# A change to a kernel

A Trainium2 kernel in Tile for eight cores. Each change is traced through the code before it is run; then its result is given, and at the end why.

## The inputs

From the reference program:

~~~python
kernel_name = 'mk_sandwich_d1_jaxref_r8_81556a'
~~~

The reference program's inputs, by name, type and shape, before any split over the cores:

~~~text
L0_attn_hidden_states: bfloat16 [8, 256, 512]
L0_attn_w_in: bfloat16 [1284, 512]
L0_attn_conv_w: bfloat16 [768, 4]
L0_attn_conv_b: bfloat16 [768]
L0_attn_A_log: bfloat16 [4]
L0_attn_D: bfloat16 [4]
L0_attn_dt_bias: bfloat16 [4]
L0_attn_w_out: bfloat16 [512, 512]
L0_attn_ln1_w: bfloat16 [512]
L0_attn_ln2_w: bfloat16 [512]
L0_attn_gate_w: bfloat16 [1792, 512]
L0_attn_up_w: bfloat16 [1792, 512]
L0_attn_down_w: bfloat16 [512, 1792]
L0_ffn_W_up: bfloat16 [512, 512]
L0_ffn_gate_w: bfloat16 [4, 512]
L0_ffn_expert_bias: bfloat16 [4]
L0_ffn_lora_A: bfloat16 [4, 8, 512]
L0_ffn_lora_B: bfloat16 [4, 512, 8]
~~~

## The kernel

This version passes the check below.

~~~python
import math
from contextlib import ExitStack
from concourse import mybir
from concourse.kernels.custom_comms.operand import get_peer_info
from concourse.libnrt import PhysicalAddress
from concourse.replica_groups import logical_to_physical_core_id
F32 = mybir.dt.float32
BF = mybir.dt.bfloat16
H16 = mybir.dt.float16
AF = mybir.ActivationFunctionType
OP = mybir.AluOpType
ET = mybir.EngineType
GROUPS = [list(range(8))]
EPS = 1e-5
DT_SCALE = 2.0 ** -8
Y_SCALE = 2.0 ** -7
O_SCALE = 2.0 ** -15
A_FLOOR = -30000.0
EPS_O = EPS * O_SCALE * O_SCALE
def input_shard_spec():
    a = ("core_a", "core_b", "hbm")
    return {
        "L0_attn_hidden_states": (a, None, None),
        "L0_attn_w_out": (a, None),
        "L0_attn_gate_w": (a, None),
        "L0_attn_up_w": (a, None),
        "L0_attn_down_w": (a, None),
        "L0_ffn_W_up": (a, None),
    }
def kernel(tc, ins, outs):
    nc = tc.nc
    V, S, T, G = nc.vector, nc.scalar, nc.tensor, nc.gpsimd
    A = lambda n: ins["L0_attn_" + n]
    F = lambda n: ins["L0_ffn_" + n]
    out = outs[0]
    fl = lambda t: t.rearrange("p h q -> p (h q)")
    def bcast(ap, n):
        return ap.unsqueeze(2).broadcast_to([ap.shape[0], ap.shape[1], n])
    def mid(ap, n):
        return ap.unsqueeze(1).broadcast_to([ap.shape[0], n, ap.shape[1]])
    with (
        tc.sbuf_pool(name="const", bufs=1) as cp,
        tc.sbuf_pool(name="work", bufs=2) as wp,
        tc.psum_pool(name="tp", bufs=2) as tpp,
        tc.psum_pool(name="mm", bufs=4) as mmp,
        tc.psum_pool(name="po", bufs=1) as pop,
        tc.manual_schedule(engines={ET.PE, ET.DVE, ET.Activation, ET.Pool, ET.SP}),
        ExitStack() as es,
    ):
        def ctile(shape, dt, name):
            return cp.tile(shape, dt, name=name, tag=name)
        def wtile(shape, dt, name):
            return wp.tile(shape, dt, name=name, tag=name)
        def mm():
            return mmp.tile([128, 512], F32, name="mm", tag="mm")
        def ob_psum(c):
            return pop.tile([128, 512], F32, name=f"po{c}", tag=f"po{c}")
        def mmb():
            return mmp.tile([128, 1024], BF, name="mm", tag="mm")
        def tp(dt):
            return tpp.tile([128, 512 if dt == F32 else 1024], dt, name="tp", tag="tp")
        x = ctile([128, 2, 512], BF, "x")
        wT = ctile([128, 4, 768], BF, "wT")
        zT = ctile([128, 4, 512], BF, "zT")
        mg = [ctile([128, 4, 224], BF, f"mg{m}") for m in range(2)]
        won = ctile([128, 512], BF, "won")
        dn = ctile([128, 896], BF, "dn")
        sm = ctile([40, 512], BF, "sm")
        lnv = ctile([8, 128], BF, "lnv")
        cwn = ctile([6, 128, 4], BF, "cwn")
        cbn = ctile([6, 128], BF, "cbn")
        vec4 = ctile([128, 4, 4], BF, "vec4")
        lbn = ctile([128, 4, 32], BF, "lbn")
        win = A("w_in")
        xin = A("hidden_states")[0, :, :]
        dsh = A("down_w")[:, :].rearrange("o (t c) -> t o c", t=2)
        L = nc.sync.dma_start
        for c in range(2):
            L(out=x[:, c, :], in_=xin[c * 128:(c + 1) * 128, :])
        S.dma_start(out=sm[0:4, :], in_=win[1280:1284, :])
        S.dma_start(out=vec4[:, 1, :], in_=A("A_log")[:].partition_broadcast(128))
        nc.sync.dma_start_transpose(out=wT[:], in_=win[512:1280, :])
        nc.sync.dma_start_transpose(out=zT[:], in_=win[0:512, :])
        nc.sync.dma_start_transpose(out=mg[0][:], in_=A("gate_w")[:, :])
        nc.sync.dma_start_transpose(out=mg[1][:], in_=A("up_w")[:, :])
        L(out=dn[0:64], in_=dsh[0])
        L(out=dn[64:128], in_=dsh[1])
        L(out=vec4[:, 2, :], in_=A("D")[:].partition_broadcast(128))
        idb = ctile([128, 128], BF, "idb")
        idh = ctile([128, 128], H16, "idh")
        m1 = ctile([128, 128], BF, "m1")
        ones = ctile([128, 256], BF, "ones")
        half = ctile([128, 1], F32, "half")
        mhalf = ctile([128, 2], F32, "mhalf")
        epsx = ctile([128, 2], F32, "epsx")
        epso = ctile([128, 1], F32, "epso")
        e4 = ctile([128, 4], F32, "e4")
        two4 = ctile([128, 4], F32, "two4")
        xp = ctile([128, 6, 259], H16, "xp")
        warm = ctile([128, 1], F32, "warm")
        def diag(t, val):
            G.memset(t[:], 0.0)
            G.affine_select(out=t[:], in_=t[:], compare_op=OP.not_equal, fill=val, base=0, pattern=[[-1, 128]], channel_multiplier=1)
        V.memset(ones[:], 1.0)
        V.memset(warm[:], 1.0)
        V.memset(mhalf[:], -0.5)
        V.memset(half[:], 0.5)
        V.memset(two4[:], 2.0)
        V.memset(epsx[:, 0:1], EPS * O_SCALE ** -2)
        V.memset(epsx[:, 1:2], EPS * EPS)
        V.memset(epso[:], EPS_O)
        V.memset(e4[:], math.e)
        V.memset(xp[:, :, 0:3], 0.0)
        G.dma_start(out=lnv[0:4, :], in_=A("ln1_w")[:].rearrange("(a p) -> a p", p=128))
        G.dma_start(out=cwn[:], in_=A("conv_w")[:, :].rearrange("(a p) k -> a p k", p=128))
        G.dma_start(out=vec4[:, 0, :], in_=A("dt_bias")[:].partition_broadcast(128))
        diag(idb, 1.0)
        diag(idh, 1.0)
        G.dma_start(out=won[0:64, :], in_=A("w_out")[:, :])
        G.dma_start(out=won[64:128, :], in_=F("W_up")[:, :])
        G.dma_start(out=cbn[:], in_=A("conv_b")[:].rearrange("(a p) -> a p", p=128))
        G.dma_start(out=lnv[4:8, :], in_=A("ln2_w")[:].rearrange("(a p) -> a p", p=128))
        S.activation(warm[:], warm[:], AF.Sqrt)
        pos = [ob_psum(0), ob_psum(1)]
        def warmup(n):
            for i in range(n):
                T.matmul(pos[i % 2][:, i // 2 % 2 * 256:i // 2 % 2 * 256 + 256], lhsT=ones[:, 0:128], rhs=ones[:, 0:256], start=i < 4, stop=True, skip_group_check=True)
        def rstd(dst, src):
            G.tensor_tensor(out=dst, in0=src, in1=mhalf[:, 0:src.shape[1]], op=OP.pow)
        warmup(14)
        woT = ctile([128, 8, 4, 64], BF, "woT")
        wuT = ctile([128, 8, 4, 64], BF, "wuT")
        guT = [ctile([128, 4, 8, 224], BF, f"guT{m}") for m in range(2)]
        dT = [ctile([128, 8, 7, 64], BF, f"dT{t}") for t in range(2)]
        allo = [ctile([128, 8, 512], BF, f"allo{c}") for c in range(2)]
        def send(n, o, i, pat):
            inc = cc.remote_dma_broadcast_einops(o[:], i[:], remote_sem=cc.sems[n], repeat=pat)
            return lambda: cc.wait_inc(cc.sems[n], inc, acquire=[o[:]])
        xm = ctile([128, 2, 512], H16, "xm")
        h1n = ctile([128, 2, 512], H16, "h1n")
        hT = ctile([128, 4, 256], H16, "hT")
        lnT = ctile([128, 8], F32, "lnT")
        cwT = ctile([128, 6, 4], F32, "cwT")
        cbT = ctile([128, 6], F32, "cbT")
        sT = ctile([128, 4, 40], BF, "sT")
        av = ctile([128, 4], F32, "av")
        al4 = ctile([128, 4], F32, "al4")
        mvx = [ctile([128, 2], F32, f"mvx{c}") for c in range(2)]
        vex = [ctile([128, 1], F32, f"vex{c}") for c in range(2)]
        sdx = [ctile([128, 2], F32, f"sdx{c}") for c in range(2)]
        nmx = [ctile([128, 1], F32, f"nmx{c}") for c in range(2)]
        rsx = [ctile([128, 2], F32, f"rsx{c}") for c in range(2)]
        st = [wtile([128, 6], F32, "bst") for c in range(2)]
        def sqrt_x(c, n):
            S.activation(sdx[c][:, n:n + 1], mvx[c][:, 1:2], AF.Sqrt, bias=epsx[:, n:n + 1], scale=1.0 + EPS if n else O_SCALE ** -2)
        V.bn_stats(out=st[0][:], in_=x[:, 0, :])
        V.bn_aggr(out=mvx[0][:], in_=st[0][:])
        sqrt_x(0, 1)
        V.bn_stats(out=st[1][:], in_=x[:, 1, :])
        V.reciprocal(out=rsx[0][:, 1:2], in_=sdx[0][:, 1:2])
        V.bn_aggr(out=mvx[1][:], in_=st[1][:])
        sqrt_x(1, 1)
        sqrt_x(0, 0)
        sqrt_x(1, 0)
        S.activation(warm[:], warm[:], AF.Softplus)
        G.tensor_copy(al4[:], vec4[:, 1, :])
        G.tensor_tensor(out=av[:], in0=e4[:], in1=al4[:], op=OP.pow)
        p = mmb()
        T.transpose(p[:, 0:4], lnv[0:4, :], idb[0:4, 0:4])
        for k in range(4):
            T.transpose(p[:, 16 + k * 6:16 + (k + 1) * 6], cwn[:, :, k], idb[0:6, 0:6])
        p2 = mmb()
        for k in range(4):
            T.transpose(p2[:, k * 4:(k + 1) * 4], sm[0:4, k * 128:(k + 1) * 128], idb[0:4, 0:4])
        warmup(3)
        def h1n_e(c):
            V.tensor_scalar(out=h1n[:, c, :], in0=x[:, c, :], scalar1=mvx[c][:, 0:1], scalar2=rsx[c][:, 1:2], op0=OP.subtract, op1=OP.mult)
        h1n_e(0)
        V.tensor_copy(lnT[:, 0:4], p[:, 0:4])
        V.reciprocal(out=rsx[1][:, 1:2], in_=sdx[1][:, 1:2])
        V.tensor_copy(cwT[:].rearrange("p b k -> p k b"), p[:, 16:40].rearrange("p (k b) -> p k b", k=4))
        h1n_e(1)
        V.tensor_copy(sT[:, :, 0:4], p2[:, 0:16].rearrange("p (k f) -> p k f", k=4))
        cdg = ctile([128, 4, 4, 128], BF, "cdg")
        def conv_diag(b0):
            G.affine_select(
                out=cdg[:, b0:b0 + 2].rearrange("p b k m -> p (b k) m"),
                in_=bcast(cwT[:, b0:b0 + 2].rearrange("p b k -> p (b k)"), 128),
                compare_op=OP.is_equal, fill=0.0, base=0, pattern=[[0, 8], [-1, 128]], channel_multiplier=1)
        conv_diag(0)
        G.memset(m1[:], 1.0)
        G.affine_select(out=m1[:], in_=m1[:], compare_op=OP.is_gt, fill=0.0, base=0, pattern=[[-1, 128]], channel_multiplier=1)
        for c in range(2):
            ph = tp(H16)
            for k in range(4):
                T.transpose(ph[:, k * 128:(k + 1) * 128], h1n[:, c, k * 128:(k + 1) * 128], idh[:])
            V.tensor_tensor(
                out=hT[:, :, c * 128:(c + 1) * 128],
                in0=ph[:, 0:512].rearrange("p (k t) -> p k t", k=4),
                in1=bcast(lnT[:, 0:4], 128), op=OP.mult)
        warmup(6)
        pd = mm()
        for c in range(2):
            for k in range(4):
                T.matmul(pd[:, c * 4:c * 4 + 4], lhsT=hT[:, k, c * 128:(c + 1) * 128], rhs=sT[:, k, 0:4], start=k == 0, stop=k == 3)
        u = ctile([128, 8], F32, "u")
        dt = ctile([128, 8], F32, "dt")
        a = ctile([128, 8], F32, "a")
        ahb = ctile([128, 8], H16, "ahb")
        dts = ctile([128, 8], F32, "dts")
        by2 = lambda t: t.rearrange("p (c h) -> p c h", c=2)
        V.tensor_tensor(out=by2(u[:]), in0=by2(pd[:, 0:8]), in1=mid(vec4[:, 0, :], 2), op=OP.add)
        S.activation(dt[:], u[:], AF.Softplus)
        S.activation(warm[:], warm[:], AF.Exp)
        V.scalar_tensor_tensor(out=by2(a[:]), in0=by2(dt[:]), scalar=-1.0, in1=mid(av[:], 2), op0=OP.mult, op1=OP.mult)
        V.tensor_scalar(out=ahb[:], in0=a[:], scalar1=A_FLOOR, scalar2=None, op0=OP.max)
        V.tensor_scalar(out=dts[:], in0=dt[:], scalar1=DT_SCALE, scalar2=None, op0=OP.mult)
        for c in range(2):
            V.reciprocal(out=rsx[c][:, 0:1], in_=sdx[c][:, 0:1])
            V.scalar_tensor_tensor(out=nmx[c][:], in0=mvx[c][:, 0:1], scalar=-1.0, in1=rsx[c][:, 0:1], op0=OP.mult, op1=OP.mult)
        rhi = ctile([128, 8, 128], H16, "rhi")
        for c in range(2):
            h4 = slice(c * 4, c * 4 + 4)
            G.affine_select(out=rhi[:, h4], in_=bcast(ahb[:, h4], 128), compare_op=OP.is_ge, fill=0.0, base=0, pattern=[[0, 4], [1, 128]], channel_multiplier=-1)
        def wi(b, k):
            return zT[:, k, b * 128:(b + 1) * 128] if b < 4 else wT[:, k, (b - 4) * 128:(b - 3) * 128]
        def inproj(b0):
            pz = mm()
            for j in range(2):
                for k in range(4):
                    T.matmul(pz[:, j * 256:(j + 1) * 256], lhsT=wi(b0 + j, k), rhs=hT[:, k, :], start=k == 0, stop=k == 3)
            return pz
        def xp_e(pz, b0, eng):
            eng(xp[:, b0:b0 + 2, 3:259], pz[:].rearrange("p (j t) -> p j t", j=2))
        mwo = ctile([128, 4, 64], BF, "mwo")
        mwu = ctile([128, 4, 64], BF, "mwu")
        md = [ctile([128, 7, 64], BF, f"md{t}") for t in range(2)]
        pz8 = inproj(8)
        pz4 = inproj(4)
        conv_diag(2)
        G.dma_start(out=lbn[:], in_=F("lora_B")[:, :, :].rearrange("e (p a) r -> p e (a r)", p=128))
        G.dma_start(out=sm[4:8, :], in_=F("gate_w")[:, :])
        G.dma_start(out=sm[8:40, :], in_=F("lora_A")[:, :, :].rearrange("e r h -> (e r) h"))
        G.dma_start(out=vec4[:, 3, :], in_=F("expert_bias")[:].partition_broadcast(128))
        cc = es.enter_context(tc.collective(
            replica_groups=GROUPS, shared_outs=[woT[:], wuT[:], guT[0][:], guT[1][:], dT[0][:], dT[1][:], allo[0][:], allo[1][:]], sems=11))
        edt = ctile([128, 2, 4, 128], F32, "edt")
        ebc = ctile([128, 4, 128], F32, "ebc")
        wdec = ctile([128, 4], F32, "wdec")
        cva = ctile([128, 2, 256], F32, "cva")
        def cva_e(k):
            for j in range(2):
                b = 4 + j
                if k == 0:
                    V.tensor_scalar(out=cva[:, j], in0=xp[:, b, 0:256], scalar1=cwT[:, b, 0:1], scalar2=None, op0=OP.mult)
                    continue
                V.scalar_tensor_tensor(out=cva[:, j], in0=xp[:, b, k:k + 256], scalar=cwT[:, b, k:k + 1], in1=cva[:, j], op0=OP.mult, op1=OP.add)
        def decay(c):
            pD = mm()
            T.matmul(pD[:], lhsT=m1[:], rhs=fl(rhi[:, c * 4:c * 4 + 4]), start=True, stop=True)
            S.activation(fl(edt[:, c]), pD[:], AF.Exp)
        def mask(c):
            G.affine_select(out=edt[:, c], in_=edt[:, c], compare_op=OP.is_ge, fill=0.0, base=0, pattern=[[0, 4], [1, 128]], channel_multiplier=-1)
        xp_e(pz8, 4, V.tensor_copy)
        xp_e(pz4, 0, V.tensor_copy)
        cva_e(0)
        decay(0)
        pz6 = inproj(6)
        xp_e(pz6, 2, V.tensor_copy)
        cva_e(1)
        decay(1)
        pC = mm()
        T.matmul(pC[:], lhsT=ones[:, 0:128], rhs=fl(rhi[:, 4:8]), start=True, stop=True)
        S.activation(fl(ebc[:]), pC[:], AF.Exp)
        pw = mm()
        T.matmul(pw[:, 0:4], lhsT=m1[:], rhs=ahb[:, 0:4], start=True, stop=True)
        S.activation(wdec[:], pw[:, 0:4], AF.Exp)
        S.activation(warm[:], warm[:], AF.Silu)
        pwo = tp(BF)
        for k in range(4):
            T.transpose(pwo[:, k * 128:(k + 1) * 128], won[:, k * 128:(k + 1) * 128], idb[:])
        T.transpose(pwo[:, 512:520], lnv[:], idb[0:8, 0:8])
        T.transpose(pwo[:, 520:526], cbn[:], idb[0:6, 0:6])
        pv = pwo[:, 0:512].rearrange("p (k m c) -> p k m c", k=4, m=2)
        V.tensor_copy(mwo[:], pv[:, :, 0, :])
        V.tensor_copy(cbT[:], pwo[:, 520:526])
        waits = [send(0, woT, mwo, "R p k c -> S p R k c")]
        for m in range(2):
            waits.append(send(1 + m, guT[m], mg[m], "R p k c -> S p k R c"))
        mask(0)
        mask(1)
        cva_e(2)
        cva_e(3)
        V.tensor_tensor(out=edt[:, 0], in0=edt[:, 0], in1=bcast(dts[:, 0:4], 128), op=OP.mult)
        V.tensor_tensor(out=wdec[:], in0=wdec[:], in1=dts[:, 0:4], op=OP.mult)
        V.tensor_copy(mwu[:], pv[:, :, 1, :])
        V.tensor_copy(lnT[:, 4:8], pwo[:, 516:520])
        ddg = ctile([128, 4, 128], BF, "ddg")
        dsc = ctile([128, 4], F32, "dsc")
        V.tensor_scalar(out=dsc[:], in0=vec4[:, 2, :], scalar1=DT_SCALE, scalar2=None, op0=OP.mult)
        G.affine_select(out=ddg[:], in_=bcast(dsc[:], 128), compare_op=OP.is_equal, fill=0.0, base=0, pattern=[[0, 4], [-1, 128]], channel_multiplier=1)
        G.tensor_tensor(out=edt[:, 1], in0=edt[:, 1], in1=bcast(dts[:, 4:8], 128), op=OP.mult)
        lbc = ctile([128, 4, 4, 8], BF, "lbc")
        G.tensor_copy(lbc[:], lbn[:].rearrange("p e (a r) -> p a e r", a=4))
        xc = ctile([128, 6, 256], H16, "xc")
        def conv(b0):
            pz = mm()
            for j in range(2):
                b = b0 + j
                for k in range(4):
                    T.matmul(pz[:, j * 256:(j + 1) * 256], lhsT=cdg[:, b, k, :], rhs=xp[:, b, k:k + 256], start=k == 0, stop=k == 3)
            for j in range(2):
                S.activation(xc[:, b0 + j, :], pz[:, j * 256:(j + 1) * 256], AF.Silu, bias=cbT[:, b0 + j:b0 + j + 1])
        tk = ctile([128, 3, 128], H16, "tk")
        sz = ctile([128, 4, 256], H16, "sz")
        y16 = ctile([128, 4, 256], H16, "y16")
        xs = ctile([128, 4, 128], H16, "xs")
        sts = ctile([128, 4, 128], H16, "sts")
        ce = ctile([128, 4, 128], H16, "ce")
        att = [ctile([128, 512], H16, f"att{c}") for c in range(2)]
        csl = [slice(c * 128, (c + 1) * 128) for c in range(2)]
        def att_mm(c):
            pa = mm()
            T.matmul(pa[:], lhsT=xc[:, 1, csl[c]], rhs=xc[:, 2:6, csl[c]], start=True, stop=True)
            return pa
        def att_e(c, pa, q=None):
            qs = slice(0, 512) if q is None else slice(q * 256, q * 256 + 256)
            V.tensor_tensor(out=att[c][:, qs], in0=pa[:, qs], in1=fl(edt[:, c])[:, qs], op=OP.mult)
        def z_mm(b0):
            pz = inproj(b0)
            S.activation(sz[:, b0:b0 + 2, :], pz[:].rearrange("p (j t) -> p j t", j=2), AF.Silu)
        def y_out(c, py, h0, n):
            V.scalar_tensor_tensor(out=y16[:, h0:h0 + n, csl[c]], in0=py[:, 0:n * 128].rearrange("p (h q) -> p h q", h=n), scalar=Y_SCALE, in1=sz[:, h0:h0 + n, csl[c]], op0=OP.mult, op1=OP.mult)
        def outproj_h0(c):
            po = pos[c]
            S.activation(po[:], x[:, c, :], AF.Identity, bias=nmx[c][:], scale=rsx[c][:, 0:1])
            return po
        def outproj(c, po, hs):
            for h in hs:
                T.matmul(po[:], lhsT=y16[:, h, csl[c]], rhs=woT[:, :, h, :], start=False, stop=h == 3, skip_group_check=True)
        lbT = ctile([32, 512], BF, "lbT")
        def small_weights_t():
            p, pb = tp(BF), tp(BF)
            for k in range(4):
                T.transpose(p[:, k * 40:(k + 1) * 40], sm[:, k * 128:(k + 1) * 128], idb[0:40, 0:40])
            for q in range(4):
                T.transpose(pb[0:32, q * 128:(q + 1) * 128], lbc[:, q].rearrange("p e r -> p (e r)"), idb[:])
            return p, pb
        def small_weights_e(p, pb):
            S.copy(sT[:, :, 4:40], p[:, 0:160].rearrange("p (k f) -> p k f", k=4)[:, :, 4:40])
            S.copy(lbT[:].rearrange("e (p a) -> e a p", a=4), pb[0:32, 0:512].rearrange("e (a p) -> e a p", a=4))
        conv(0)
        conv(2)
        for j in range(2):
            S.activation(xc[:, 4 + j, :], cva[:, j], AF.Silu, bias=cbT[:, 4 + j:5 + j])
        z_mm(0)
        ptk = tp(H16)
        T.transpose(ptk[:, 0:128], xc[:, 0, 0:128], idh[:])
        T.transpose(ptk[:, 128:256], xc[:, 0, 128:256], idh[:])
        T.transpose(ptk[:, 256:384], xc[:, 1, 0:128], idh[:])
        V.tensor_copy(tk[:], ptk[:, 0:384].rearrange("p (j t) -> p j t", j=3))
        for h in range(4):
            V.tensor_scalar(out=xs[:, h, :], in0=tk[:, 0, :], scalar1=wdec[:, h:h + 1], scalar2=None, op0=OP.mult)
        z_mm(2)
        pa0 = att_mm(0)
        att_e(0, pa0, 0)
        att_e(0, pa0, 1)
        ps = mm()
        T.matmul(ps[:], lhsT=tk[:, 2, :], rhs=fl(xs[:]), start=True, stop=True)
        pa1 = att_mm(1)
        S.copy(fl(sts[:]), ps[:])
        po0, po1 = outproj_h0(0), outproj_h0(1)
        for q in range(2):
            qs = slice(q * 256, q * 256 + 256)
            py0 = mm()
            T.matmul(py0[:, 0:256], lhsT=tk[:, 0, :], rhs=fl(ddg[:])[:, qs], start=True, stop=False)
            T.matmul(py0[:, 0:256], lhsT=tk[:, 0, :], rhs=att[0][:, qs], start=False, stop=True)
            y_out(0, py0, 2 * q, 2)
        att_e(1, pa1)
        V.tensor_tensor(out=ce[:], in0=xc[:, 2:6, 128:256], in1=ebc[:], op=OP.mult)
        small_t = small_weights_t()
        waits[0]()
        outproj(0, po0, range(4))
        small_weights_e(*small_t)
        py1 = mm()
        T.matmul(py1[:], lhsT=tk[:, 1, :], rhs=fl(ddg[:]), start=True, stop=False)
        T.matmul(py1[:], lhsT=tk[:, 1, :], rhs=att[1][:], start=False, stop=False)
        for h in range(4):
            T.matmul(py1[:, h * 128:(h + 1) * 128], lhsT=sts[:, h, :], rhs=ce[:, h, :], start=False, stop=h == 3)
        def rms_sq(c, po):
            sq = wtile([128, 512], F32, "sq")
            ss = wtile([128, 1], F32, "ss")
            S.activation(sq[:], po[:], AF.Square, scale=512.0 ** -0.5, accum_out=ss[:])
            r2 = wtile([128, 1], F32, "r2")
            ms = wtile([128, 1], F32, "ms")
            V.tensor_scalar(out=ms[:], in0=ss[:], scalar1=EPS_O, scalar2=None, op0=OP.add)
            rstd(r2[:], ms[:])
            return r2
        def rms_h2(po, r2):
            h2 = [wtile([128, 256], H16, f"h2{q}") for q in range(2)]
            for q in range(2):
                S.activation(h2[q][:], po[:, q * 256:(q + 1) * 256], AF.Copy, scale=r2[:])
            return h2
        def h2t(c, h2):
            ts = []
            for q in range(2):
                p = tp(H16)
                for k in range(2):
                    T.transpose(p[:, k * 128:(k + 1) * 128], h2[q][:, k * 128:(k + 1) * 128], idh[:])
                t = ctile([128, 2, 128], H16, f"h2T{c}{q}")
                V.tensor_tensor(out=t[:], in0=p[:, 0:256].rearrange("p (k t) -> p k t", k=2), in1=bcast(lnT[:, 4 + 2 * q:6 + 2 * q], 128), op=OP.mult)
                ts += [t[:, 0, :], t[:, 1, :]]
            return ts
        pdn = tp(BF)
        for j in range(7):
            T.transpose(pdn[:, j * 128:(j + 1) * 128], dn[:, j * 128:(j + 1) * 128], idb[:])
        r2_0 = rms_sq(0, po0)
        h2_0 = rms_h2(po0, r2_0)
        y_out(1, py1, 0, 4)
        pv = pdn[:, 0:896].rearrange("p (j t c) -> p j t c", j=7, t=2)
        V.tensor_copy(md[0][:], pv[:, :, 0, :])
        V.tensor_copy(md[1][:], pv[:, :, 1, :])
        outproj(1, po1, range(2))
        h2T = [h2t(0, h2_0), None]
        outproj(1, po1, range(2, 4))
        waits.append(send(3, dT[0], md[0], "R p j c -> S p R j c"))
        waits.append(send(4, dT[1], md[1], "R p j c -> S p R j c"))
        waits.append(send(5, wuT, mwu, "R p k c -> S p R k c"))
        for w in waits[1:]:
            w()
        def gu_mm(c, b0, n, m):
            gf = guT[m][:].rearrange("p k r c -> p k (r c)")
            pp = mm()
            for j in range(n):
                b = b0 + j
                for k in range(4):
                    T.matmul(pp[:, j * 128:(j + 1) * 128], lhsT=gf[:, k, b * 128:(b + 1) * 128], rhs=h2T[c][k], start=k == 0, stop=k == 3)
            return pp
        def gate_e(pg, n):
            sg = wp.tile([128, 512], BF, name="sg", tag="sg", bufs=4)
            S.activation(sg[:, 0:n * 128], pg[:, 0:n * 128], AF.Silu)
            return sg
        def act_e(sg, pu, n):
            act = wp.tile([128, 4, 128], BF, name="act", tag="act", bufs=5)
            V.scalar_tensor_tensor(out=act[:, 0:n, :].rearrange("p j t -> p (j t)"), in0=sg[:, 0:n * 128], scalar=O_SCALE, in1=pu[:, 0:n * 128], op0=OP.mult, op1=OP.mult)
            return act
        def dn_mm(c, act, b0, n, last):
            for j in range(n):
                t, b = divmod(b0 + j, 7)
                T.matmul(pos[c][:], lhsT=act[:, j, :], rhs=dT[t][:, :, b, :], start=False, stop=last and j == n - 1, skip_group_check=True)
        obs = [ctile([128, 512], BF, f"ob{c}") for c in range(2)]
        def inv_sd(var, eps, quick):
            r = wtile([128, 1], F32, "r1")
            sd = wtile([128, 1], F32, "ve1")
            if quick:
                S.activation(sd[:], var, AF.Sqrt, bias=eps)
            else:
                V.tensor_tensor(out=sd[:], in0=var, in1=eps, op=OP.add)
                rstd(r[:], sd[:])
            return r, sd
        class Last:
            def __init__(self, c, quick):
                self.c, self.quick, self.po = c, quick, pos[c]
            def stats(self):
                st = wtile([128, 6], F32, "bst")
                self.mv = wtile([128, 2], F32, "bmv")
                V.bn_stats(out=st[:], in_=self.po[:])
                V.bn_aggr(out=self.mv[:], in_=st[:])
                self.r, self.sd = inv_sd(self.mv[:, 1:2], epso[:], self.quick)
            def cov(self):
                junk = wtile([128, 512], F32, "junk")
                self.cv = wtile([128, 1], F32, "cov")
                V.scalar_tensor_tensor(out=junk[:], in0=self.po[:], scalar=2.0 / 512, in1=xm[:, self.c, :], op0=OP.mult, op1=OP.mult, accum_out=self.cv[:])
            def norm(self):
                if self.quick:
                    V.reciprocal(out=self.r[:], in_=self.sd[:])
                self.dd = [wtile([128, 256], H16, f"dd{q}") for q in range(2)]
                for q in range(2):
                    V.tensor_scalar(out=self.dd[q][:], in0=self.po[:, q * 256:(q + 1) * 256], scalar1=self.mv[:, 0:1], scalar2=self.r[:], op0=OP.subtract, op1=OP.mult)
            def var0(self):
                t1 = wtile([128, 1], F32, "t1")
                S.activation(t1[:], self.mv[:, 1:2], AF.Copy, scale=self.r[:])
                self.c0 = wtile([128, 1], F32, "c0")
                S.activation(self.c0[:], t1[:], AF.Identity, bias=vex[self.c][:], scale=self.r[:])
            def var(self):
                self.sd = wtile([128, 1], F32, "sd")
                if self.quick:
                    S.activation(self.sd[:], self.cv[:], AF.Sqrt, bias=self.c0[:], scale=self.r[:])
                else:
                    v1 = wtile([128, 1], F32, "v1")
                    V.scalar_tensor_tensor(out=v1[:], in0=self.cv[:], scalar=self.r[:], in1=self.c0[:], op0=OP.mult, op1=OP.add)
                    G.tensor_tensor(out=self.sd[:], in0=v1[:], in1=half[:], op=OP.pow)
            def x1(self):
                self.xn = wtile([128, 512], H16, "x1")
                for q in range(2):
                    qs = slice(q * 256, (q + 1) * 256)
                    G.tensor_tensor(out=self.xn[:, qs], in0=self.dd[q][:], in1=x[:, self.c, qs], op=OP.add)
            def logits(self):
                self.lg = wtile([128, 4], F32, "lg")
                V.scalar_tensor_tensor(out=self.lg[:], in0=vec4[:, 3, :], scalar=self.sd[:], in1=self.plt[:, 0:4], op0=OP.mult, op1=OP.add)
            def eps3(self):
                self.e3 = wtile([128, 1], F32, "e3")
                V.tensor_scalar(out=self.e3[:], in0=self.sd[:], scalar1=self.sd[:], scalar2=EPS, op0=OP.mult, op1=OP.mult)
            def pxo(self, k):
                return self.pxt[k // 2][:, (k % 2) * 128:(k % 2) * 128 + 128]
            def x1m(self):
                self.xmn = [wtile([128, 256], H16, f"xmn{q}") for q in range(2)]
                for q in range(2):
                    G.tensor_tensor(out=self.xmn[q][:], in0=self.dd[q][:], in1=xm[:, self.c, q * 256:(q + 1) * 256], op=OP.add)
            def pt(self):
                self.pxt = [tp(H16), tp(H16)]
                for k in range(4):
                    T.transpose(self.pxo(k), self.xmn[k // 2][:, (k % 2) * 128:(k % 2) * 128 + 128], idh[:])
            def px0(self):
                self.pxt = [tp(F32), tp(F32)]
                for k in range(4):
                    T.matmul(self.pxo(k), lhsT=xm[:, self.c, k * 128:(k + 1) * 128], rhs=idh[:], start=k % 2 == 0, stop=False, skip_group_check=True)
            def px(self):
                for k in range(4):
                    T.matmul(self.pxo(k), lhsT=self.dd[k // 2][:, (k % 2) * 128:(k % 2) * 128 + 128], rhs=idh[:], start=False, stop=True, skip_group_check=True)
            def xT(self):
                t = [wtile([128, 2, 128], H16, f"xT{i}") for i in range(2)]
                for q in range(2):
                    S.copy(fl(t[q][:]), self.pxt[q][:, 0:256])
                self.xt = [t[k // 2][:, k % 2, :] for k in range(4)]
            def pl(self):
                self.plt = tp(F32)
                for k in range(4):
                    T.matmul(self.plt[:, 0:36], lhsT=self.xt[k], rhs=sT[:, k, 4:40], start=k == 0, stop=k == 3)
            def pf(self, q):
                if q == 0:
                    self.pft = [ob_psum(self.c), None]
                else:
                    self.pft[1] = mm()
                for k in range(4):
                    T.matmul(self.pft[q][:, 0:256], lhsT=self.xt[k], rhs=wuT[:, 4 * q:4 * q + 4, k, :], start=k == 0, stop=False)
            def pick(self):
                pl = self.plt
                mx = wtile([128, 1], F32, "mx")
                V.reduce_max(out=mx[:], in_=self.lg[:], axis=mybir.AxisListType.X)
                eq = wtile([128, 4], F32, "eq")
                V.tensor_scalar(out=eq[:], in0=self.lg[:], scalar1=mx[:, 0:1], scalar2=None, op0=OP.is_equal)
                cum = wtile([128, 4], F32, "cum")
                V.tensor_tensor_scan(out=cum[:], data0=two4[:], data1=eq[:], initial=0.0, op0=OP.mult, op1=OP.add)
                self.zm = wtile([128, 32], H16, "zm")
                V.scalar_tensor_tensor(out=self.zm[:].rearrange("p (e r) -> p e r", e=4), in0=bcast(cum[:], 8), scalar=1.0, in1=pl[:, 4:36].rearrange("p (e r) -> p e r", e=4), op0=OP.is_equal, op1=OP.mult)
            def zT(self):
                p = tp(H16)
                T.transpose(p[0:32, 0:128], self.zm[:], idh[:])
                self.zt = wtile([32, 128], H16, "zT")
                V.tensor_copy(self.zt[:], p[0:32, 0:128])
            def lora(self):
                for q in range(2):
                    T.matmul(self.pft[q][:, 0:256], lhsT=self.zt[:], rhs=lbT[:, q * 256:(q + 1) * 256], start=False, stop=True)
            def ln(self):
                st = wtile([128, 2, 6], F32, "bst2")
                self.mv = wtile([128, 2], F32, "bmv")
                for q in range(2):
                    V.bn_stats(out=st[:, q, :], in_=self.pft[q][:, 0:256])
                V.bn_aggr(out=self.mv[:], in_=st[:])
                self.r, self.sd = inv_sd(self.mv[:, 1:2], self.e3[:], self.quick)
                if self.quick:
                    V.reciprocal(out=self.r[:], in_=self.sd[:])
            def bias(self):
                self.nbr = wtile([128, 1], F32, "nbr")
                V.scalar_tensor_tensor(out=self.nbr[:], in0=self.mv[:, 0:1], scalar=-1.0, in1=self.r[:], op0=OP.mult, op1=OP.mult)
            def scale(self):
                self.nf = nf = [wtile([128, 256], H16, f"nf{q}") for q in range(2)]
                S.activation(nf[0][:], self.pft[0][:, 0:256], AF.Identity, bias=self.nbr[:], scale=self.r[:])
                V.tensor_scalar(out=nf[1][:], in0=self.pft[1][:, 0:256], scalar1=self.mv[:, 0:1], scalar2=self.r[:], op0=OP.subtract, op1=OP.mult)
            def out(self, q):
                qs = slice(q * 256, (q + 1) * 256)
                V.tensor_tensor(out=obs[self.c][:, qs], in0=self.nf[q][:], in1=self.xn[:, qs], op=OP.add)
        sp = [(0, 4), (4, 4), (8, 3), (11, 3)]
        acts = []
        def g0(i):
            return gate_e(gu_mm(0, *sp[i], 0), sp[i][1])
        def u0(i, sg):
            acts.append(act_e(sg, gu_mm(0, *sp[i], 1), sp[i][1]))
        sgs = [g0(0), g0(1)]
        h2_1 = rms_h2(po1, rms_sq(1, po1))
        sgs += [g0(2), g0(3)]
        u0(0, sgs[0])
        u0(1, sgs[1])
        h2T[1] = h2t(1, h2_1)
        u0(2, sgs[2])
        for c in range(2):
            V.tensor_scalar(out=xm[:, c, :], in0=x[:, c, :], scalar1=mvx[c][:, 0:1], scalar2=None, op0=OP.subtract)
            V.tensor_scalar(out=vex[c][:], in0=mvx[c][:, 1:2], scalar1=EPS, scalar2=None, op0=OP.add)
        u0(3, sgs[3])
        for i in range(4):
            dn_mm(0, acts[i], *sp[i], i == 3)
        sp1 = [(0, 4), (4, 3), (7, 3), (10, 2), (12, 2)]
        A0, A1 = Last(0, False), Last(1, True)
        acts = [None] * 5
        def g(i):
            b0, n = sp1[i]
            return gate_e(gu_mm(1, b0, n, 0), n)
        def u(i, sg):
            b0, n = sp1[i]
            return sg, gu_mm(1, b0, n, 1), n
        def d(i):
            b0, n = sp1[i]
            dn_mm(1, acts[i], b0, n, i == 4)
        A0.stats()
        s0 = g(0)
        u0 = u(0, s0)
        A0.norm()
        A0.x1m()
        acts[0] = act_e(*u0)
        A0.cov()
        A0.var0()
        s1 = g(1)
        u1 = u(1, s1)
        A0.pt()
        A0.xT()
        A0.var()
        A0.x1()
        acts[1] = act_e(*u1)
        d(0)
        s2 = g(2)
        A0.pl()
        A0.logits()
        A0.eps3()
        A0.pf(0)
        A0.pick()
        u2 = u(2, s2)
        A0.zT()
        acts[2] = act_e(*u2)
        A0.pf(1)
        d(1)
        s3 = g(3)
        A0.lora()
        u3 = u(3, s3)
        A0.ln()
        acts[3] = act_e(*u3)
        s4 = g(4)
        u4 = u(4, s4)
        A0.bias()
        acts[4] = act_e(*u4)
        A0.scale()
        d(2)
        d(3)
        d(4)
        S.activation(warm[:], warm[:], AF.Sqrt)
        def fsend(c, pieces):
            for arm in tc.SwitchCoreId([ET.Pool, ET.SP]):
                rank = arm.logical % 8
                place = [PhysicalAddress.from_phys(logical_to_physical_core_id(arm.logical - rank + r, arm.node_id_4), node_id=arm.node_id_4) for r in range(8)]
                for slot, ps, qs in pieces:
                    rows = slice(c * 128 + ps.start, c * 128 + ps.stop)
                    if rank:
                        peer = get_peer_info(arm.pa, place[0])
                        cc.remote_dma(
                            allo[c][ps, rank, qs], obs[c][ps, qs], remote_sem=cc.sems[slot],
                            pid=peer.peer_pid, routing_id=peer.peer_routing_id, dma_engine_mask=peer.peer_dma_mask)
                    else:
                        inc = sum(get_peer_info(place[r], place[0]).peer_dma_mask.bit_count() for r in range(1, 8))
                        cc.wait_inc(cc.sems[slot], inc, acquire=[allo[c][ps, 1:8, qs]])
                        nc.sync.dma_start(out=out[1:8, rows, qs].rearrange("r p d -> p r d"), in_=allo[c][ps, 1:8, qs])
        A1.stats()
        A0.out(1)
        A0.out(0)
        nc.sync.dma_start(out=out[0, 0:128, :], in_=obs[0][:])
        fsend(0, [(6, slice(0, 128), slice(0, 512))])
        A1.norm()
        A1.cov()
        A1.var0()
        dm = mm()
        for i in range(14):
            T.matmul(dm[:, 0:256], lhsT=ones[:, 0:128], rhs=ones[:, 0:256], start=True, stop=True)
        A1.px0()
        A1.px()
        A1.xT()
        A1.var()
        A1.x1()
        for i in range(4):
            T.matmul(dm[:, 0:256], lhsT=ones[:, 0:128], rhs=ones[:, 0:256], start=True, stop=True)
        A1.pl()
        A1.logits()
        A1.pf(0)
        A1.pf(1)
        A1.pick()
        A1.zT()
        A1.eps3()
        A1.lora()
        A1.ln()
        A1.bias()
        A1.scale()
        A1.out(1)
        A1.out(0)
        nc.sync.dma_start(out=out[0, 128:256, :], in_=obs[1][:])
        fsend(1, [(7 + i, slice(64 * (i % 2), 64 * (i % 2) + 64), slice(256 - 256 * (i // 2), 512 - 256 * (i // 2))) for i in range(4)])
~~~

## The check

Each version is built for the chip and then run in the instruction-level simulator with its race detector on. The run must end, and the outputs must be finite and agree with the reference within bounds. A version can fail by a data race, a semaphore race, a deadlock, NaN or inf, wrong values, a read of memory that it has not written, or a refusal by the build. The simulator fills memory that was never written with NaN and refuses most reads of bytes that still belong to an earlier tile. Tile gives a tile its slot at its first write; tiles of one tag take their slots in the order in which the code first writes them, while other ready work may be reordered; a deadlock over slots is found when the kernel is built.

## Change 1, to the kernel above

~~~diff
--- before.py
+++ after.py
@@ -115,19 +115,20 @@
         G.dma_start(out=cwn[:], in_=A("conv_w")[:, :].rearrange("(a p) k -> a p k", p=128))
         G.dma_start(out=vec4[:, 0, :], in_=A("dt_bias")[:].partition_broadcast(128))
         diag(idb, 1.0)
-        diag(idh, 1.0)
         G.dma_start(out=won[0:64, :], in_=A("w_out")[:, :])
         G.dma_start(out=won[64:128, :], in_=F("W_up")[:, :])
         G.dma_start(out=cbn[:], in_=A("conv_b")[:].rearrange("(a p) -> a p", p=128))
         G.dma_start(out=lnv[4:8, :], in_=A("ln2_w")[:].rearrange("(a p) -> a p", p=128))
         S.activation(warm[:], warm[:], AF.Sqrt)
         pos = [ob_psum(0), ob_psum(1)]
+        warmed = []
         def warmup(n):
-            for i in range(n):
-                T.matmul(pos[i % 2][:, i // 2 % 2 * 256:i // 2 % 2 * 256 + 256], lhsT=ones[:, 0:128], rhs=ones[:, 0:256], start=i < 4, stop=True, skip_group_check=True)
+            for i in range(len(warmed), len(warmed) + n):
+                warmed.append(i)
+                T.matmul(pos[i % 2][:, i // 2 % 2 * 256:i // 2 % 2 * 256 + 256], lhsT=ones[:, 0:128], rhs=ones[:, 0:256], start=i < 2, stop=True, skip_group_check=True)
         def rstd(dst, src):
             G.tensor_tensor(out=dst, in0=src, in1=mhalf[:, 0:src.shape[1]], op=OP.pow)
-        warmup(14)
+        warmup(15)
         woT = ctile([128, 8, 4, 64], BF, "woT")
         wuT = ctile([128, 8, 4, 64], BF, "wuT")
         guT = [ctile([128, 4, 8, 224], BF, f"guT{m}") for m in range(2)]
@@ -154,6 +155,7 @@
         def sqrt_x(c, n):
             S.activation(sdx[c][:, n:n + 1], mvx[c][:, 1:2], AF.Sqrt, bias=epsx[:, n:n + 1], scale=1.0 + EPS if n else O_SCALE ** -2)
         V.bn_stats(out=st[0][:], in_=x[:, 0, :])
+        V.tensor_copy(idh[:], idb[:])
         V.bn_aggr(out=mvx[0][:], in_=st[0][:])
         sqrt_x(0, 1)
         V.bn_stats(out=st[1][:], in_=x[:, 1, :])
@@ -172,24 +174,20 @@
         p2 = mmb()
         for k in range(4):
             T.transpose(p2[:, k * 4:(k + 1) * 4], sm[0:4, k * 128:(k + 1) * 128], idb[0:4, 0:4])
-        warmup(3)
+        warmup(1)
         def h1n_e(c):
             V.tensor_scalar(out=h1n[:, c, :], in0=x[:, c, :], scalar1=mvx[c][:, 0:1], scalar2=rsx[c][:, 1:2], op0=OP.subtract, op1=OP.mult)
         h1n_e(0)
         V.tensor_copy(lnT[:, 0:4], p[:, 0:4])
         V.reciprocal(out=rsx[1][:, 1:2], in_=sdx[1][:, 1:2])
-        V.tensor_copy(cwT[:].rearrange("p b k -> p k b"), p[:, 16:40].rearrange("p (k b) -> p k b", k=4))
+        V.tensor_copy(sT[:, :, 0:4], p2[:, 0:16].rearrange("p (k f) -> p k f", k=4))
         h1n_e(1)
-        V.tensor_copy(sT[:, :, 0:4], p2[:, 0:16].rearrange("p (k f) -> p k f", k=4))
         cdg = ctile([128, 4, 4, 128], BF, "cdg")
         def conv_diag(b0):
             G.affine_select(
                 out=cdg[:, b0:b0 + 2].rearrange("p b k m -> p (b k) m"),
                 in_=bcast(cwT[:, b0:b0 + 2].rearrange("p b k -> p (b k)"), 128),
                 compare_op=OP.is_equal, fill=0.0, base=0, pattern=[[0, 8], [-1, 128]], channel_multiplier=1)
-        conv_diag(0)
-        G.memset(m1[:], 1.0)
-        G.affine_select(out=m1[:], in_=m1[:], compare_op=OP.is_gt, fill=0.0, base=0, pattern=[[-1, 128]], channel_multiplier=1)
         for c in range(2):
             ph = tp(H16)
             for k in range(4):
@@ -198,6 +196,11 @@
                 out=hT[:, :, c * 128:(c + 1) * 128],
                 in0=ph[:, 0:512].rearrange("p (k t) -> p k t", k=4),
                 in1=bcast(lnT[:, 0:4], 128), op=OP.mult)
+            if c == 0:
+                V.tensor_copy(cwT[:].rearrange("p b k -> p k b"), p[:, 16:40].rearrange("p (k b) -> p k b", k=4))
+        G.memset(m1[:], 1.0)
+        G.affine_select(out=m1[:], in_=m1[:], compare_op=OP.is_gt, fill=0.0, base=0, pattern=[[-1, 128]], channel_multiplier=1)
+        conv_diag(0)
         warmup(6)
         pd = mm()
         for c in range(2):
@@ -265,9 +268,6 @@
         xp_e(pz4, 0, V.tensor_copy)
         cva_e(0)
         decay(0)
-        pz6 = inproj(6)
-        xp_e(pz6, 2, V.tensor_copy)
-        cva_e(1)
         decay(1)
         pC = mm()
         T.matmul(pC[:], lhsT=ones[:, 0:128], rhs=fl(rhi[:, 4:8]), start=True, stop=True)
@@ -275,6 +275,9 @@
         pw = mm()
         T.matmul(pw[:, 0:4], lhsT=m1[:], rhs=ahb[:, 0:4], start=True, stop=True)
         S.activation(wdec[:], pw[:, 0:4], AF.Exp)
+        pz6 = inproj(6)
+        xp_e(pz6, 2, V.tensor_copy)
+        cva_e(1)
         S.activation(warm[:], warm[:], AF.Silu)
         pwo = tp(BF)
         for k in range(4):
@@ -340,7 +343,7 @@
                 T.matmul(po[:], lhsT=y16[:, h, csl[c]], rhs=woT[:, :, h, :], start=False, stop=h == 3, skip_group_check=True)
         lbT = ctile([32, 512], BF, "lbT")
         def small_weights_t():
-            p, pb = tp(BF), tp(BF)
+            p, pb = mmb(), mmb()
             for k in range(4):
                 T.transpose(p[:, k * 40:(k + 1) * 40], sm[:, k * 128:(k + 1) * 128], idb[0:40, 0:40])
             for q in range(4):
@@ -361,10 +364,10 @@
         V.tensor_copy(tk[:], ptk[:, 0:384].rearrange("p (j t) -> p j t", j=3))
         for h in range(4):
             V.tensor_scalar(out=xs[:, h, :], in0=tk[:, 0, :], scalar1=wdec[:, h:h + 1], scalar2=None, op0=OP.mult)
-        z_mm(2)
         pa0 = att_mm(0)
         att_e(0, pa0, 0)
         att_e(0, pa0, 1)
+        z_mm(2)
         ps = mm()
         T.matmul(ps[:], lhsT=tk[:, 2, :], rhs=fl(xs[:]), start=True, stop=True)
         pa1 = att_mm(1)
@@ -378,10 +381,8 @@
             y_out(0, py0, 2 * q, 2)
         att_e(1, pa1)
         V.tensor_tensor(out=ce[:], in0=xc[:, 2:6, 128:256], in1=ebc[:], op=OP.mult)
-        small_t = small_weights_t()
         waits[0]()
         outproj(0, po0, range(4))
-        small_weights_e(*small_t)
         py1 = mm()
         T.matmul(py1[:], lhsT=tk[:, 1, :], rhs=fl(ddg[:]), start=True, stop=False)
         T.matmul(py1[:], lhsT=tk[:, 1, :], rhs=att[1][:], start=False, stop=False)
@@ -420,6 +421,8 @@
         pv = pdn[:, 0:896].rearrange("p (j t c) -> p j t c", j=7, t=2)
         V.tensor_copy(md[0][:], pv[:, :, 0, :])
         V.tensor_copy(md[1][:], pv[:, :, 1, :])
+        small_t = small_weights_t()
+        small_weights_e(*small_t)
         outproj(1, po1, range(2))
         h2T = [h2t(0, h2_0), None]
         outproj(1, po1, range(2, 4))
~~~

### Trace

1. The diff, hunk by hunk.
 a. `diag(idh, 1.0)` leaves the Pool queue. `V.tensor_copy(idh[:], idb[:])` enters DVE after the first `bn_stats`.
 b. `warmup` gets a running index through `warmed`, and `start=i < 4` per call becomes `start=i < 2` over all calls. The counts go from 14, 3, 6 to 15, 1, 6. Banks po0 and po1 are touched.
 c. The `sT[:, :, 0:4]` copy comes before `h1n_e(1)`. The `cwT` copy goes into the `hT` loop at c == 0, so bank `p` of tag mm is held longer.
 d. `conv_diag(0)` goes after the `hT` loop, behind the two m1 instructions on Pool.
 e. `inproj(6)`, its evacuation and `cva_e(1)` go behind `pw`. The order in tag mm changes.
 f. `small_weights_t` takes two `mmb()` tiles in place of two `tp(BF)`, and its two calls go behind the `md` copies. Tags tp and mm change.
 g. `z_mm(2)` goes behind `att_e(0, ...)`.

2. idh. Its writer is now `V.tensor_copy(idh[:], idb[:])`, bf16 to fp16, with both tiles in SBUF at [128, 128]. 0.0 and 1.0 are exact in both types. Who reads idh before it? The first reader is `T.transpose(ph[:, ...], h1n[...], idh[:])`, later in the code. idb is written by `diag(idb, 1.0)`, earlier in the code, so Tile records both edges. Does DVE waiting on Pool here close a cycle? Ahead of `diag(idb)` Pool has only three DMA starts, which read inputs and write bytes that nothing earlier touches, and `diag` itself needs nothing from DVE. The DVE memsets stand earlier on DVE's own queue. There is no cycle.

3. warmup by hand. The first call has `len(warmed)` 0, so the range 0..14 is fixed before the appends.
 - i=0: pos[0], columns 0:256, start.
 - i=1: pos[1], columns 0:256, start.
 - i=2: pos[0], columns 256:512, no start.
 - i=3: pos[1], columns 256:512, no start.
 - i=4: pos[0], columns 0:256, no start, and so on to i=14.
 - The second call gives i=15, and the third gives 16..21.

 Does i=2 add onto never-written PSUM (NaN)? The Trainium skill's PSUM page says a start matmul clears the written-bits of the whole 2 KiB bank in the quadrants it writes, here all four since lhsT has 128 columns. So at i=2 the bits of columns 256:512 are clear and the write overwrites. The same holds for i=3 on pos[1]. From i=4 on, the matmuls add 128 to finite sums.

4. What do the bits mean later? `outproj_h0` has ScalarE write all of `po[:]`, then `outproj` accumulates with `start=False`. By the PSUM page, ScalarE writes do not change bits, so every column must have its bit set by then. After i=3 all 512 columns of both banks are set, and no later start touches these banks before `outproj`. The ScalarE seed is therefore added to, and it replaces the warmup sums. `skip_group_check=True` stays on these matmuls.

5. cwT and sT. `p` in the loop is still the outer `mmb()` tile; the `p` in the helper functions is local to them. Columns 16:40 of it are written by the four cwn transposes. The cwT copy stands in the code before `conv_diag(0)`, which now follows the loop, and before `cva_e`, so no read of cwT precedes its write. sT columns 0:4 are read first by `pd`, after the loop.

 Does the longer life of `p` starve tag mm? First writes: p 1, p2 2, pd 3, pz8 4, pz4 5. Only pz4 needs a slot back. The slot of p frees after the c == 0 cwT copy on DVE, which needs ph for c=0; PE issued that before pd, pz8 and pz4. That order can proceed.

6. Pool order is now m1 memset, m1 select, `conv_diag(0)`, rhi. The m1 reader is `decay` on PE, later in the code. rhi needs ahb from DVE, and ahb needs pd, which does not read cdg. `conv_diag(0)` needs only the cwT copy, which DVE issues before the u addition. cdg blocks 0 and 1 are read by `conv(0)` much later.

7. pz6. The mm order becomes pD0 6, pD1 7, pC 8, pw 9, pz6 10. pD0, pD1, pC and pw are each freed by an Exp on ScalarE that waits only on its own matmul. pz8 and pz4 are freed by DVE copies at the head of DVE's stretch. PE can reach pz6 once pD0 is released. DVE then writes xp blocks 2 and 3 before `conv(2)` reads them. `cva_e` 0, 1, 2, 3 keep their order, reading xp blocks 4 and 5 from pz8. `mask` still follows both `decay` calls.

8. z_mm(2). The mm order is conv 11 and 12, z0 13, pa0 14, z2 15, ps 16, pa1 17, py0 18 and 19, py1 20. Does anything need `sz[:, 2:4]` sooner? The first reader is `y_out` with h0=2, after the move. pa0 needs edt and xc, neither coming from z2. Slots: 18, 19 and 20 each need a free slot of the tag; `att_e(0)` on DVE, already ahead, frees pa0, z2's Silu frees z2, and `S.copy(fl(sts[:]), ps[:])` frees ps. ScalarE has z2's Silu, the sts copy, then the two seeds: none waits on py0.

9. small weights in mm. p is 21 and pb is 22, each 1024 bf16 = 2 KiB, one bank, as `mmb` already gives. p and pb each need a free slot; the two `y_out(0)` calls and then `att_e(1)`, all on DVE, free those of py0 and pa1. py1 is freed by `y_out(1, py1, 0, 4)`. On PE, the transposes follow `pdn` and precede `outproj(1, ...)`.

 On ScalarE the two copies follow rms_sq and rms_h2 of row 0. Those need po0, issued on PE earlier, and Pool's pow, whose input is a DVE addition ahead of `y_out(1)`. No link leads back to the small transposes. The gate matmul tiles 23 onward get slots that are all freed by work issued earlier.

10. Contents. sm rows 4:40 and lbn are loaded by the Pool DMAs before the collective, and lbc is copied on Pool; all stand earlier in the code. Every sm row 0..39 has a writer. The readers of `sT[:, :, 4:40]` and lbT are `pl` and `lora`, far later. The sT columns 0:4 read by pd are disjoint from the ScalarE write.

11. Tag tp now runs ph, ph, pwo, ptk, pdn, then the h2t tiles. pdn needs pwo freed: its last readers, the mwu and lnT copies, are on DVE before ptk's copy. `h2t` needs the slots of ptk, then pdn, whose md copies precede it on DVE. `pv` is read for mwu before it is rebound to pdn. No remote send or wait was moved relative to the others: `waits[0]()` still stands right before `outproj(0, ...)`.

12. Weighing. Nothing found leads to a fault; the pool sizes stay at 2 + 4 + 2 = 8 banks. The riskiest new access is the unstarted matmul at i=2 into a half bank, closed by the whole-bank clear that `start=i < 2` performs at i=0 and i=1. Next is the pair of `mmb()` tiles, closed by `att_e(1, pa1)` and `y_out(0, ...)` ahead of them. The forecast is a pass.

Verdict before the run: it passes the check (chance of passing: 91 in 100).

### Result

The version passed the check.

## Why change 1 passed

A near version read memory that it had not written, or went out of bounds:

~~~text
concourse.bass_interp.WorkerFailure: Worker process crashed during simulation: 1 (exit code 1), 2 (exit code 1), 3 (exit code 1), 4 (exit code 1), 5 (exit code 1), 6 (exit code 1), 7 (exit code 1), 8 (exit code 1)
Worker 1 raised RuntimeError: Attempt to read data for sbuf tensor cwT_198 (id: 43) accessed memory that's uninitialized
(The other workers' errors are in this exception's `raised`, and on stderr.)
~~~

From that version to this one:

~~~diff
--- before.py
+++ after.py
@@ -189,7 +189,4 @@
                 in_=bcast(cwT[:, b0:b0 + 2].rearrange("p b k -> p (b k)"), 128),
                 compare_op=OP.is_equal, fill=0.0, base=0, pattern=[[0, 8], [-1, 128]], channel_multiplier=1)
-        conv_diag(0)
-        G.memset(m1[:], 1.0)
-        G.affine_select(out=m1[:], in_=m1[:], compare_op=OP.is_gt, fill=0.0, base=0, pattern=[[-1, 128]], channel_multiplier=1)
         for c in range(2):
             ph = tp(H16)
@@ -202,4 +199,7 @@
             if c == 0:
                 V.tensor_copy(cwT[:].rearrange("p b k -> p k b"), p[:, 16:40].rearrange("p (k b) -> p k b", k=4))
+        G.memset(m1[:], 1.0)
+        G.affine_select(out=m1[:], in_=m1[:], compare_op=OP.is_gt, fill=0.0, base=0, pattern=[[-1, 128]], channel_multiplier=1)
+        conv_diag(0)
         warmup(6)
         pd = mm()
~~~

The easiest place to break was the late write of `cwT`. The change moves its only writer, `V.tensor_copy(cwT[:].rearrange("p b k -> p k b"), ...)`, into the transpose loop under `if c == 0:`, after the first `hT` product. `conv_diag(0)` reads `cwT[:, b0:b0 + 2]` on Pool.

Tile builds dependencies from accesses in the order the code makes them, so a read coded ahead of its writer gets no edge to that write; the write is instead ordered behind the read. This version keeps the read legal by placing `conv_diag(0)` after the loop. The other readers, in `conv_diag(2)` and `cva_e`, come later still.

The near version differs only in leaving `conv_diag(0)`, and the two m1 instructions, ahead of the loop. Its message says `cwT_198` was read while "uninitialized". The message does not name the reader. By elimination it is `conv_diag(0)`, the only `cwT` reader coded before the write there. The m1 pair does not touch `cwT`.

The second risk is `start=i < 2`. The Trainium skill's PSUM page says a starting matmul clears the written-bits of its whole bank in the quadrants it writes, so i=2 and i=3 overwrite the other halves, and all 512 columns are set before the `outproj` sums.

On a chip. No chip run of this version is shown, and a pass in the simulator leaves that open.

The trace in hindsight. The forecast was right. Step 5 decided it: it placed the `cwT` copy ahead of `conv_diag(0)` in the code, which is what the near version lacks. Step 12 ranked the i=2 matmul as riskiest, while the near run broke on `cwT`. The recounts agree: mm tiles 1 to 22, tp order, warmup indices 0..14, 15 and 16..21, and 8 banks. Step 6 names only `decay` as a reader of m1; the `pw` matmul reads it too, also later in the code, so its conclusion stands. No step's conclusion proved false here. The pass settles that the slots of steps 7 to 9 lead to no deadlock, when the kernel is built, and the unstarted warmup matmuls of step 3, in the simulator. No step rested on left-out lines.

To carry over. When a tile's only writer is moved later in the code, list every reader of that tile and check that each is coded after the new place, since a read coded first gets no dependency on the write.
